# A change to a kernel

A Trainium2 kernel in Tile. Each change is traced through the code before it is run; then its result is given, and at the end why.

## The inputs

From the reference program:

~~~python
kernel_name = 'mk_decoder_postln_d1_seqx_r8_1e11f3'
~~~

The reference program's inputs, by name, type and shape:

~~~text
x: float32 [32, 64, 256]
ctx_512: float32 [32, 64, 64]
L0_attn_memory: float32 [256, 128]
L0_attn_Wq: float32 [1024, 256]
L0_attn_Wk: float32 [1024, 128]
L0_attn_Wv: float32 [1024, 128]
L0_attn_Wo: float32 [256, 1024]
L0_attn_log_beta: float32 [8]
L0_attn_g_state: float32 [256]
L0_attn_b_state: float32 [256]
L0_attn_g_mem: float32 [128]
L0_attn_b_mem: float32 [128]
L0_xattn_Wq: float32 [2048, 256]
L0_xattn_w_kc_q: float32 [16, 128, 192]
L0_xattn_w_kc_kv: float32 [16, 128, 64]
L0_xattn_W_qr: float32 [16, 192, 64]
L0_xattn_W_kr: float32 [16, 64, 64]
L0_xattn_Wo: float32 [256, 2048]
L0_ffn_weight: float32 [256, 256]
L0_ffn_scale_weight: float32 [256]
L0_ffn_bias: float32 [256]
~~~

## The kernel

This version passes the check below.

~~~python
from contextlib import ExitStack
import numpy as np
import concourse.bass as bass
import concourse.tile as tile
from concourse import mybir
from concourse.masks import make_identity
from concourse._compat import with_exitstack
F32 = mybir.dt.float32
AF = mybir.ActivationFunctionType
ALU = mybir.AluOpType
AX = mybir.AxisListType
PSUM = bass.MemoryType.PSUM
P = 128
NT = 2048
D = 256
NPAIR = NT // (2 * P)
H = 8
N = 256
MD = 128
STEPS = 3
NEWTON = 7
XG = 8
DC = 64
EPS = 1e-5
TOP = 8
NS = D + H
SLACK = 1e-3
STREAMS = 3
GUESS = (-0.472, 2.806)
@with_exitstack
def decoder_kernel(ctx: ExitStack, tc: tile.TileContext, t: dict, out: bass.AP):
    nc = tc.nc
    const = ctx.enter_context(tc.tile_pool(name="const", bufs=1))
    ps_s = ctx.enter_context(tc.tile_pool(name="ps_s", bufs=3, space=PSUM))
    ps_t = ctx.enter_context(tc.tile_pool(name="ps_t", bufs=2, space=PSUM))
    ps_m = ctx.enter_context(tc.tile_pool(name="ps_m", bufs=2, space=PSUM))
    ps_o = ctx.enter_context(tc.tile_pool(name="ps_o", bufs=1, space=PSUM))
    nc.scalar.add_instruction(
        mybir.InstLoadActFuncSet(
            name=nc.get_next_instruction_name(), engine=mybir.EngineType.Activation, ins=[], outs=[], act_func_set_id=6
        )
    )
    ident = const.tile([P, P], F32, name="ident")
    make_identity(nc, ident)
    eps = const.tile([P, 1], F32, name="eps")
    nc.gpsimd.memset(eps, EPS)
    one = const.tile([P, 1], F32, name="one")
    nc.gpsimd.memset(one, 1.0)
    first = const.tile([P, 2 * H, TOP], F32, name="first")
    nc.gpsimd.memset(first, 1.0)
    nc.gpsimd.memset(first[:, :, 0:1], 0.0)
    inv_k = const.tile([P, 1, TOP], F32, name="inv_k")
    rsq_k = const.tile([P, 1, TOP], F32, name="rsq_k")
    for k in range(TOP):
        nc.gpsimd.memset(inv_k[:, :, k : k + 1], 1.0 / (k + 1))
        nc.gpsimd.memset(rsq_k[:, :, k : k + 1], float(1.0 / np.sqrt(k + 1)))
    WK = const.tile([P, 2, H, N], F32, name="WK")
    VK = const.tile([P, 2, H, N], F32, name="VK")
    VO = const.tile([P, 2, H, NS], F32, name="VO")
    B = const.tile([P, 2, XG * P], F32, name="B")
    C = const.tile([P, XG, D], F32, name="C")
    fw = const.tile([P, 2, D], F32, name="fw")
    fb = const.tile([P, D], F32, name="fb")
    gb = const.tile([P, 2, 2], F32, name="gb")
    kvr = const.tile([P, NT // P, DC], F32, name="kvr")
    sums = const.tile([P, NPAIR, STEPS, 2, H], F32, name="sums")
    small = ctx.enter_context(tc.tile_pool(name="small", bufs=4))
    def ln_apply(dst, x2, n):
        st = small.tile([P, 2, 6], F32, tag="ln_st", name="ln_st")
        mv = small.tile([P, 2, 2], F32, tag="ln_mv", name="ln_mv")
        rs = small.tile([P, 2], F32, tag="ln_rs", name="ln_rs")
        tt = small.tile([P, 2], F32, tag="ln_tt", name="ln_tt")
        for j in range(n):
            nc.vector.bn_stats(st[:, j, :], x2[:, j, :])
            nc.vector.bn_aggr(mv[:, j, :], st[:, j, :])
        var = mv[:, 0:n, 1]
        rs, tt = rs[:, 0:n], tt[:, 0:n]
        nc.scalar.activation(rs, var, AF.Ln, bias=eps)
        nc.scalar.activation(rs, rs, AF.Exp, scale=-0.5)
        nc.vector.scalar_tensor_tensor(tt, var, EPS, rs, ALU.add, ALU.mult)
        nc.vector.scalar_tensor_tensor(tt, tt, -0.5, rs, ALU.mult, ALU.mult)
        nc.vector.scalar_tensor_tensor(rs, tt, 1.5, rs, ALU.add, ALU.mult)
        for j in range(n):
            nc.vector.tensor_scalar(
                dst[:, j, :], x2[:, j, :], mv[:, j, 0:1], rs[:, j : j + 1], ALU.subtract, ALU.mult
            )
    with tc.tile_pool(name="aprep", bufs=1) as ap1, tc.tile_pool(name="aload", bufs=3) as ap3:
        mem = ap1.tile([P, 2, MD], F32, name="mem")
        nc.sync.dma_start(mem, t["memory"].rearrange("(c p) d -> p c d", p=P))
        gbm = ap1.tile([P, 2], F32, name="gbm")
        nc.sync.dma_start(gbm[:, 0:1], t["g_mem"].rearrange("(p o) -> p o", o=1))
        nc.sync.dma_start(gbm[:, 1:2], t["b_mem"].rearrange("(p o) -> p o", o=1))
        hb = ap1.tile([P, H], F32, name="hb")
        nc.sync.dma_start(hb, t["log_beta"].partition_broadcast(P))
        for c in range(2):
            nc.scalar.dma_start(gb[:, c, 0:1], t["g_state"][c * P : (c + 1) * P].rearrange("(p o) -> p o", o=1))
            nc.scalar.dma_start(gb[:, c, 1:2], t["b_state"][c * P : (c + 1) * P].rearrange("(p o) -> p o", o=1))
        nc.scalar.activation(hb, hb, AF.Exp)
        nc.vector.tensor_scalar_mul(hb, hb, 0.5)
        mz = ap1.tile([P, 2, MD], F32, name="mz")
        ln_apply(mz, mem, 2)
        mnT = ap1.tile([P, N], F32, name="mnT")
        pt = ps_t.tile([P, 4, P], F32, tag="pt", name="pt_mem")
        for c in range(2):
            nc.tensor.transpose(pt[:, c, :], mz[:, c, :], ident)
        nc.vector.tensor_scalar(
            mnT, pt[:, 0:2, :].rearrange("p c n -> p (c n)"), gbm[:, 0:1], gbm[:, 1:2], ALU.mult, ALU.add
        )
        nc.gpsimd.memset(VO[:, :, :, D:NS], 0.0)
        for h in range(H):
            nc.gpsimd.memset(VO[:, :, h, D + h : D + h + 1], 1.0)
            wqv = ap3.tile([P, D + MD], F32, tag="wqv", name=f"wqv{h}")
            wk = ap3.tile([P, MD], F32, tag="wk", name=f"wk{h}")
            wo = ap3.tile([P, D], F32, tag="wo", name=f"wo{h}")
            rows = slice(h * P, (h + 1) * P)
            nc.sync.dma_start(wqv[:, 0:D], t["Wq"][rows, :])
            nc.sync.dma_start(wk, t["Wk"][rows, :])
            nc.sync.dma_start(wqv[:, D : D + MD], t["Wv"][rows, :])
            nc.sync.dma_start(wo, t["WoT"][rows, :])
            pg = ps_s.tile([P, 512], F32, tag="ps", name=f"pg{h}")
            nc.tensor.matmul(pg[:, 0 : D + MD], wk, wqv, start=True, stop=True)
            gp = ap3.tile([P, D + MD], F32, tag="gp", name=f"gp{h}")
            nc.scalar.copy(gp, pg[:, 0 : D + MD])
            pr = ps_m.tile([P, 512], F32, tag="pm", name=f"pr{h}")
            nc.tensor.matmul(pr[:, 0:N], gp[:, D : D + MD], mnT, start=True, stop=True)
            nc.tensor.matmul(pr[:, N : N + D], wqv[:, D : D + MD], wo, start=True, stop=True)
            ru = ap3.tile([P, N + D], F32, tag="ru", name=f"ru{h}")
            nc.scalar.activation(ru[:, 0:N], pr[:, 0:N], AF.Copy, scale=hb[:, h : h + 1])
            nc.scalar.copy(ru[:, N : N + D], pr[:, N : N + D])
            pk = ps_s.tile([P, 2, N], F32, tag="ps", name=f"pk{h}")
            for c in range(2):
                nc.tensor.matmul(pk[:, c, :], gp[:, c * P : (c + 1) * P], mnT, start=True, stop=True)
            nc.vector.tensor_scalar_mul(WK[:, :, h, :], pk, hb[:, h : h + 1])
            for c in range(2):
                last = small.tile([P, 1], F32, tag="last", name="last")
                pv = ps_m.tile([P, 512], F32, tag="pm", name=f"pv{h}_{c}")
                nc.tensor.matmul(pv, mnT[:, c * P : (c + 1) * P], ru, start=True, stop=True)
                nc.scalar.activation(last, pv[:, N - 1 : N], AF.Identity, scale=-1.0, bias=one)
                nc.vector.tensor_scalar(VK[:, c, h, :], pv[:, 0:N], last, None, ALU.add)
                nc.scalar.copy(VO[:, c, h, 0:D], pv[:, N : N + D])
        cs = ap1.tile([P, 2, DC], F32, tag="cs", name="cs")
        kv = ap1.tile([P, NT // P, DC], F32, tag="kv", name="kv")
        nc.gpsimd.dma_start(cs, t["rope"])
        nc.gpsimd.dma_start(kv, t["kv"].rearrange("(i p) d -> p i d", p=P))
        nc.gpsimd.dma_start(fw, t["fwT"].rearrange("(c p) o -> p c o", p=P))
        fs = ap1.tile([P, D], F32, name="fs")
        nc.gpsimd.dma_start(fs, t["fscale"].partition_broadcast(P))
        nc.gpsimd.dma_start(fb, t["fbias"].partition_broadcast(P))
        for c in range(2):
            nc.gpsimd.tensor_mul(fw[:, c, :], fw[:, c, :], fs)
        half = DC // 2
        wide = [P, NT // P, half]
        rot = ap1.tile([P, NT // P, DC], F32, tag="rot", name="rot")
        for a, b in ((0, half), (half, 0)):
            nc.gpsimd.tensor_mul(
                rot[:, :, a : a + half],
                kv[:, :, b : b + half],
                cs[:, 1:2, a : a + half].to_broadcast(wide),
            )
        nc.gpsimd.tensor_mul(kvr, kv, cs[:, 0:1, :].to_broadcast([P, NT // P, DC]))
        nc.gpsimd.tensor_add(kvr, kvr, rot)
    xload = ctx.enter_context(tc.tile_pool(name="xload", bufs=1))
    xp = ctx.enter_context(tc.tile_pool(name="xp", bufs=STREAMS + 1))
    wk2 = ctx.enter_context(tc.tile_pool(name="wk2", bufs=2))
    c4 = ctx.enter_context(tc.tile_pool(name="c4", bufs=4))
    sp = ctx.enter_context(tc.tile_pool(name="sp", bufs=STREAMS * H + 3))
    wp = ctx.enter_context(tc.tile_pool(name="wp", bufs=4))
    rp = ctx.enter_context(tc.tile_pool(name="rp", bufs=4))
    tp = ctx.enter_context(tc.tile_pool(name="tp", bufs=STREAMS))
    def prepare():
        for g in range(XG):
            wq = xload.tile([P, 2, D], F32, tag="xwq", name=f"xwq{g}")
            wc = xload.tile([96, 2, 2, P], F32, tag="xwc", name=f"xwc{g}")
            wr = xload.tile([64, 2, 192], F32, tag="xwr", name=f"xwr{g}")
            wkr = xload.tile([64, 2, DC], F32, tag="xwkr", name=f"xwkr{g}")
            wkv = xload.tile([P, 2, DC], F32, tag="xwkv", name=f"xwkv{g}")
            wo = xload.tile([P, 2, D], F32, tag="xwo", name=f"xwo{g}")
            rows = slice(g * 2 * P, (g + 1) * 2 * P)
            nc.sync.dma_start(wr, t["W_qrT"][g])
            nc.sync.dma_start(wkr, t["W_krT"][g])
            nc.sync.dma_start(wc, t["w_kc_qT"][g])
            nc.sync.dma_start(wq, t["xWq"][rows, :].rearrange("(h k) i -> k h i", k=P))
            nc.sync.dma_start(wkv, t["w_kc_kv"][2 * g : 2 * g + 2].rearrange("h k d -> k h d"))
            nc.sync.dma_start(wo, t["xWoT"][rows, :].rearrange("(h k) o -> k h o", k=P))
            pe = ps_m.tile([P, 512], F32, tag="pm", name=f"pe{g}")
            for h in range(2):
                for c in range(2):
                    at = (2 * h + c) * DC
                    nc.tensor.matmul(
                        pe[0:96, at : at + DC], wr[:, h, c * 96 : (c + 1) * 96], wkr[:, h, :], start=True, stop=True
                    )
            e_sb = xload.tile([96, 4, DC], F32, tag="xe", name=f"xe{g}")
            nc.scalar.copy(e_sb, pe[0:96, 0 : 4 * DC].rearrange("p (a d) -> p a d", d=DC))
            pf = ps_m.tile([P, 512], F32, tag="pm", name=f"pf{g}")
            for h in range(2):
                for c in range(2):
                    nc.tensor.matmul(
                        pf[:, h * DC : (h + 1) * DC], wc[:, h, c, :], e_sb[:, 2 * h + c, :], start=(c == 0), stop=(c == 1)
                    )
            f_sb = xload.tile([P, 2, DC], F32, tag="xf", name=f"xf{g}")
            nc.scalar.copy(f_sb, pf[:, 0 : 2 * DC].rearrange("p (a d) -> p a d", d=DC))
            pb = ps_m.tile([P, 512], F32, tag="pm", name=f"pb{g}")
            for c in range(2):
                for h in range(2):
                    at = (2 * c + h) * DC
                    nc.tensor.matmul(
                        pb[:, at : at + DC], wq[:, h, c * P : (c + 1) * P], f_sb[:, h, :], start=True, stop=True
                    )
            nc.vector.tensor_copy(
                B[:, :, g * P : (g + 1) * P], pb[:, 0 : 2 * P].rearrange("p (c d) -> p c d", d=P)
            )
            pc = ps_m.tile([P, 512], F32, tag="pm", name=f"pc{g}")
            for h in range(2):
                nc.tensor.matmul(pc[h * DC : (h + 1) * DC, 0:D], wkv[:, h, :], wo[:, h, :], start=True, stop=True)
            nc.scalar.copy(C[:, g, :], pc[:, 0:D])
            yield 8
    ROWS = 2 * H
    def row(name):
        return small.tile([P, ROWS], F32, tag=name, name=name)
    def scores(top, at, operands):
        ps = ps_s.tile([P, 2, N], F32, tag="ps", name="ps")
        for k in range(2):
            left, right = operands(k)
            for c in range(2):
                nc.tensor.matmul(ps[:, k, :], left[:, c, :], right[:, c, :], start=(c == 0), stop=(c == 1))
        s = sp.tile([P, 2, N], F32, tag="s", name="s")
        nc.scalar.copy(s, ps)
        for k in range(2):
            nc.vector.max(top[:, at + k, :], s[:, k, :])
        return s
    def guess(top):
        x1 = top[:, :, 0:1]
        y = tp.tile([P, ROWS, TOP], F32, tag="t_y", name="t_y")
        nc.vector.tensor_tensor(y, top, x1.to_broadcast([P, ROWS, TOP]), ALU.subtract)
        y2 = tp.tile([P, ROWS, TOP], F32, tag="t_y2", name="t_y2")
        nc.vector.tensor_mul(y2, y, y)
        m = tp.tile([P, ROWS, TOP], F32, tag="t_m", name="t_m")
        flat = lambda a: a.rearrange("p r k -> p (r k)")
        nc.vector.tensor_tensor_scan(flat(m), flat(first), flat(y), 0.0, ALU.mult, ALU.add)
        q = tp.tile([P, ROWS, TOP], F32, tag="t_q", name="t_q")
        nc.vector.tensor_tensor_scan(flat(q), flat(first), flat(y2), 0.0, ALU.mult, ALU.add)
        yield 0.8
        c1 = y2
        nc.vector.tensor_tensor(c1, m, inv_k.to_broadcast([P, ROWS, TOP]), ALU.mult)
        nc.vector.tensor_mul(m, m, c1)
        nc.vector.tensor_sub(m, m, q)
        nc.vector.tensor_scalar(m, m, 1.0, 1e-12, ALU.add, ALU.max)
        nc.scalar.activation(m, m, AF.Ln)
        nc.scalar.activation(m, m, AF.Exp, scale=0.5)
        yield 1.6
        nc.vector.tensor_tensor(m, m, rsq_k.to_broadcast([P, ROWS, TOP]), ALU.mult)
        nc.vector.tensor_sub(m, c1, m)
        nc.vector.tensor_tensor(m, m, y, ALU.min)
        tau = small.tile([P, ROWS, 1], F32, tag="tau8", name="tau8")
        nc.vector.tensor_reduce(tau, m, AX.X, ALU.max)
        d = row("d8")
        nc.vector.tensor_sub(d, y[:, :, TOP - 1], tau[:, :, 0])
        e = row("e8")
        nc.vector.tensor_scalar(e, d, GUESS[1], GUESS[0], ALU.mult, ALU.add)
        nc.vector.scalar_tensor_tensor(e, e, 0.0, d, ALU.max, ALU.mult)
        a = row("a0")
        nc.vector.scalar_tensor_tensor(a, tau[:, :, 0], -1.0, e, ALU.mult, ALU.subtract)
        yield 1.6
        return a
    def evaluate(s, bias, st):
        for j in range(2):
            for hp in range(H // 2):
                r = rp.tile([P, N, 2], F32, tag="r", name="r")
                for k in range(2):
                    at = j * H + 2 * hp + k
                    nc.scalar.activation(r[:, :, k], s[j][hp][:, k, :], AF.Relu, bias=bias[:, at : at + 1])
                nc.vector.bn_stats(st[:, j * (H // 2) + hp, :], r.rearrange("p n k -> p (n k)"))
                yield 0.8
    def norm(st):
        mean, m2 = st[:, :, 1:5:3], st[:, :, 2:6:3]
        f = small.tile([P, ROWS // 2, 2], F32, tag="f", name="f")
        nc.vector.scalar_tensor_tensor(f, mean, float(N), mean, ALU.mult, ALU.mult)
        nc.vector.tensor_add(f, f, m2)
        return mean, f
    def pairs(a):
        return a.rearrange("p (a k) -> p a k", k=2)
    def slope(mean, f, a):
        g = row("g")
        nc.vector.tensor_mul(pairs(g), mean, pairs(a))
        nc.vector.reciprocal(g, g)
        nc.vector.tensor_mul(pairs(g), f, pairs(g))
        lf = row("lf")
        nc.scalar.activation(pairs(lf), f, AF.Ln)
        e = row("e")
        nc.vector.scalar_tensor_tensor(e, lf, -1.0 / (2 * N), g, ALU.mult, ALU.mult)
        return g, e
    def threshold(s, top):
        x1 = top[:, :, 0]
        a = yield from guess(top)
        b = row("b")
        nc.vector.tensor_sub(b, a, x1)
        st = small.tile([P, ROWS // 2, 6], F32, tag="st", name="st")
        yield from evaluate(s, b, st)
        mean, f = norm(st)
        g0, e0 = slope(mean, f, a)
        yield 0.7
        ex = row("ex")
        nc.scalar.activation(ex, e0, AF.Exp)
        a1 = row("a1")
        nc.vector.tensor_mul(a1, a, ex)
        b = row("b")
        nc.vector.tensor_sub(b, a1, x1)
        w = row("w")
        nc.vector.scalar_tensor_tensor(w, e0, 1e-20, g0, ALU.add, ALU.mult)
        nc.vector.reciprocal(w, w)
        yield 0.7
        st = small.tile([P, ROWS // 2, 6], F32, tag="st", name="st")
        yield from evaluate(s, b, st)
        mean, f = norm(st)
        g1, e1 = slope(mean, f, a1)
        yield 0.7
        c = row("c")
        nc.vector.tensor_sub(c, g0, g1)
        nc.vector.tensor_mul(c, c, w)
        nc.vector.scalar_tensor_tensor(c, c, 0.5, e1, ALU.mult, ALU.mult)
        nc.vector.tensor_scalar(c, c, 0.5, -0.5, ALU.min, ALU.max)
        nc.vector.scalar_tensor_tensor(c, c, 1.0, e1, ALU.subtract, ALU.mult)
        h = row("h")
        nc.vector.scalar_tensor_tensor(h, c, 0.5, c, ALU.mult, ALU.mult)
        nc.vector.tensor_sub(h, h, c)
        nc.vector.scalar_tensor_tensor(h, h, 1.0, a1, ALU.add, ALU.mult)
        b = row("b")
        nc.vector.tensor_sub(b, h, x1)
        yield 1.4
        return b
    def threshold_long(s, top):
        x1 = top[:, :, 0]
        b = row("b")
        nc.vector.tensor_scalar(b, x1, -1.0, 1.0, ALU.mult, ALU.add)
        for it in range(NEWTON):
            st = small.tile([P, ROWS // 2, 6], F32, tag="st", name="st")
            yield from evaluate(s, b, st)
            mean, f = norm(st)
            d = row("d")
            rm = row("rm")
            nc.vector.reciprocal(pairs(rm), mean)
            if it == NEWTON - 1:
                nc.vector.tensor_scalar(pairs(d), f, 1.0, 0.5, ALU.subtract, ALU.mult)
            else:
                nc.scalar.activation(pairs(d), f, AF.Ln)
                nc.scalar.activation(d, d, AF.Exp, scale=0.5)
                nc.vector.tensor_sub(pairs(d), f, pairs(d))
            nc.vector.scalar_tensor_tensor(d, d, -1.0 / N, rm, ALU.mult, ALU.mult)
            new = row("b")
            nc.vector.tensor_add(new, b, d)
            b = new
            yield 1.0
        return b
    def weights(s, b, at):
        wT = wp.tile([P, 2, 2, P], F32, tag="wT", name="wT")
        for k in range(2):
            nc.vector.tensor_scalar(s[:, k, :], s[:, k, :], b[:, at + k : at + k + 1], 0.0, ALU.add, ALU.max)
        pt = ps_t.tile([P, 4, P], F32, tag="pt", name="pt_w")
        for k in range(2):
            for c in range(2):
                nc.tensor.transpose(pt[:, 2 * k + c, :], s[:, k, c * P : (c + 1) * P], ident)
        nc.scalar.activation(wT.rearrange("p h c n -> p (h c) n"), pt, AF.Square)
        return wT
    def transpose_pair(x2, name):
        pt = ps_t.tile([P, 4, P], F32, tag="pt", name=name)
        for c in range(2):
            for j in range(2):
                nc.tensor.transpose(pt[:, 2 * c + j, :], x2[:, j, c * P : (c + 1) * P], ident)
        return pt.rearrange("p (c j) n -> p c (j n)", c=2)
    def cross_tile(i, j, xT, y):
        kvd = wk2.tile([P, 2, DC], F32, tag="kvd", name="kvd")
        nc.gpsimd.tensor_copy(kvd, kvr[:, i : i + 1, :].to_broadcast([P, 2, DC]))
        bd = wk2.tile([P, 2, P], F32, tag="bd", name="bd")
        nc.gpsimd.memset(bd, 0.0)
        pt = ps_t.tile([P, 4, P], F32, tag="pt", name="pt_kv")
        nc.tensor.transpose(pt[:, 0, :], kvd.rearrange("p a d -> p (a d)"), ident)
        for a in range(2):
            rows = slice(a * DC, (a + 1) * DC)
            nc.vector.tensor_copy(bd[rows, :, rows], pt[rows, 0, :].rearrange("p (b l) -> p b l", b=2))
        pt = ps_t.tile([P, 4, P], F32, tag="pt", name="pt_bd")
        for b in range(2):
            nc.tensor.transpose(pt[:, b, :], bd[:, b, :], ident)
        kvbd = wk2.tile([P, 2, P], F32, tag="kvbd", name="kvbd")
        nc.scalar.copy(kvbd, pt[:, 0:2, :])
        yT = c4.tile([P, XG, P], F32, tag="c4", name="yT")
        for g in range(2):
            ps = ps_m.tile([P, 4, P], F32, tag="pm", name="py")
            for k in range(4):
                at = (4 * g + k) * P
                for c in range(2):
                    nc.tensor.matmul(
                        ps[:, k, :], B[:, c, at : at + P], xT[:, c, j * P : (j + 1) * P], start=(c == 0), stop=(c == 1)
                    )
            nc.scalar.copy(yT[:, 4 * g : 4 * g + 4, :], ps)
        e = c4.tile([P, 2 * XG, DC], F32, tag="c4", name="e")
        for g in range(2):
            ps = ps_m.tile([P, 4, P], F32, tag="pm", name="px")
            for k in range(4):
                for b in range(2):
                    rows = slice(b * DC, (b + 1) * DC)
                    nc.tensor.matmul(
                        ps[rows, k, :],
                        yT[:, 4 * g + k, rows],
                        bd[:, b, :],
                        start=True,
                        stop=True,
                    )
            psv = ps.rearrange("p k (h l) -> p (k h) l", h=2)
            mx = small.tile([P, 8, 1], F32, tag="xmx", name="xmx")
            nc.vector.tensor_reduce(mx, psv, AX.X, ALU.max)
            nc.vector.tensor_tensor(e[:, 8 * g : 8 * g + 8, :], psv, mx.to_broadcast([P, 8, DC]), ALU.subtract)
        nc.scalar.activation(e, e, AF.Exp)
        sm = small.tile([P, 2 * XG, 1], F32, tag="xsm", name="xsm")
        nc.vector.tensor_reduce(sm, e, AX.X, ALU.add)
        nc.vector.reciprocal(sm, sm)
        nc.gpsimd.tensor_mul(e, e, sm.to_broadcast([P, 2 * XG, DC]))
        yield 6
        ef = e.rearrange("p h l -> p (h l)")
        eT = c4.tile([P, XG, P], F32, tag="c4", name="eT")
        for g in range(2):
            pt = ps_t.tile([P, 4, P], F32, tag="pt", name="pt_e")
            for k in range(4):
                at = (4 * g + k) * P
                nc.tensor.transpose(pt[:, k, :], ef[:, at : at + P], ident)
            nc.scalar.copy(eT[:, 4 * g : 4 * g + 4, :], pt)
        cT = c4.tile([P, XG, P], F32, tag="c4", name="cT")
        for b in range(2):
            cols = slice(b * DC, (b + 1) * DC)
            pc = ps_m.tile([P, XG, DC], F32, tag="pm", name="pctx")
            nc.tensor.matmul(pc, kvbd[:, b, :], eT[:, :, cols], start=True, stop=True)
            nc.vector.tensor_copy(cT[:, :, cols], pc)
        po = ps_m.tile([P, D], F32, tag="pm", name="po_x")
        for g in range(XG):
            nc.tensor.matmul(po, cT[:, g, :], C[:, g, :], start=(g == 0), stop=(g == XG - 1))
        nc.vector.tensor_add(y[:, j, :], po, y[:, j, :])
        yield 6
    xv = t["x"].rearrange("(q j p) d -> q p j d", j=2, p=P)
    ov = out.rearrange("(q j p) d -> q p j d", j=2, p=P)
    HP = H // 2
    ITEMS = [(j, hp) for j in range(2) for hp in range(HP)]
    def pair(q, find):
        y = xp.tile([P, 2, D], F32, tag="x", name=f"x{q}")
        nc.sync.dma_start(y, xv[q])
        z = wk2.tile([P, 2, D], F32, tag="z", name=f"z{q}")
        ln_apply(z, y, 2)
        pt = transpose_pair(z, f"pt_z{q}")
        zT = wk2.tile([P, 2, 2 * P], F32, tag="xT", name=f"zT{q}")
        for c in range(2):
            nc.vector.tensor_scalar(zT[:, c, :], pt[:, c, :], gb[:, c, 0:1], gb[:, c, 1:2], ALU.mult, ALU.add)
        yield 4
        s = [[None] * HP, [None] * HP]
        top = tp.tile([P, ROWS, TOP], F32, tag="top", name="top")
        for j, hp in ITEMS:
            s[j][hp] = scores(
                top, j * H + 2 * hp, lambda k: (zT[:, :, j * P : (j + 1) * P], WK[:, :, 2 * hp + k, :])
            )
            yield 1.8
        for step in range(STEPS):
            b = yield from find(s, top)
            top = tp.tile([P, ROWS, TOP], F32, tag="top", name="top")
            ready = []
            po = None
            for n in range(len(ITEMS) + 1):
                if n < len(ITEMS):
                    j, hp = ITEMS[n]
                    ready.append(weights(s[j][hp], b, j * H + 2 * hp))
                if n == 0:
                    continue
                j, hp = ITEMS[n - 1]
                wT = ready.pop(0)
                if step < STEPS - 1:
                    s[j][hp] = scores(top, j * H + 2 * hp, lambda k: (wT[:, k], VK[:, :, 2 * hp + k, :]))
                    nc.gpsimd.tensor_copy(sums[:, q, step, j, 2 * hp : 2 * hp + 2], s[j][hp][:, :, N - 1])
                else:
                    if hp == 0:
                        po = ps_o.tile([P, NS], F32, tag="po", name="po_a")
                    for k in range(2):
                        for c in range(2):
                            nc.tensor.matmul(
                                po,
                                wT[:, k, c, :],
                                VO[:, c, 2 * hp + k, :],
                                start=(hp == 0 and k == 0 and c == 0),
                                stop=(hp == HP - 1 and k == 1 and c == 1),
                            )
                    if hp == HP - 1:
                        nc.vector.tensor_add(y[:, j, :], po[:, 0:D], y[:, j, :])
                        nc.vector.tensor_copy(sums[:, q, step, j, :], po[:, D:NS])
                yield 2.2
        ln_apply(y, y, 2)
        yield 2
        pt = transpose_pair(y, f"pt_x1{q}")
        xT = wk2.tile([P, 2, 2 * P], F32, tag="xT", name=f"x1T{q}")
        nc.scalar.copy(xT, pt)
        yield 2
        for j in range(2):
            yield from cross_tile(2 * q + j, j, xT, y)
        ln_apply(y, y, 2)
        yield 2
        pt = transpose_pair(y, f"pt_x2{q}")
        xT = wk2.tile([P, 2, 2 * P], F32, tag="xT", name=f"x2T{q}")
        nc.scalar.copy(xT, pt)
        for j in range(2):
            nc.gpsimd.tensor_add(y[:, j, :], y[:, j, :], fb)
            po = ps_m.tile([P, D], F32, tag="pm", name="po_f")
            for c in range(2):
                nc.tensor.matmul(po, xT[:, c, j * P : (j + 1) * P], fw[:, c, :], start=(c == 0), stop=(c == 1))
            nc.vector.tensor_add(y[:, j, :], po, y[:, j, :])
        o = wk2.tile([P, 2, D], F32, tag="z", name=f"o{q}")
        ln_apply(o, y, 2)
        nc.sync.dma_start(ov[q], o)
        yield 4
    def run(find, others):
        queue = list(range(NPAIR))
        running = [[18.0 * i, i, pair(queue.pop(0), find)] for i in range(STREAMS)]
        running += [[0.0, STREAMS + i, g] for i, g in enumerate(others)]
        while running:
            turn = min(running)
            try:
                turn[0] += next(turn[2])
            except StopIteration:
                if queue and turn[1] < STREAMS:
                    turn[2] = pair(queue.pop(0), find)
                else:
                    running.remove(turn)
    run(threshold, [prepare()])
    flat = sums.rearrange("p q s j h -> p (q s j h)")
    far = tp.tile([P, NPAIR * STEPS * ROWS], F32, tag="far", name="far", bufs=1)
    good = small.tile([P, 1], F32, tag="good", name="good")
    nc.vector.tensor_scalar(far, flat, 1.0 - SLACK, None, ALU.is_ge)
    nc.vector.scalar_tensor_tensor(far, flat, 1.0 + SLACK, far, ALU.is_le, ALU.mult)
    nc.vector.tensor_reduce(good, far, AX.X, ALU.add)
    pn = ps_m.tile([1, 1], F32, tag="pm", name="pn")
    nc.tensor.matmul(pn, good, one, start=True, stop=True)
    off = small.tile([1, 1], mybir.dt.int32, tag="off", name="off")
    nc.vector.tensor_scalar(off, pn, P * NPAIR * STEPS * ROWS - 0.5, None, ALU.is_le)
    again = nc.values_load(off[0:1, 0:1], min_val=0, max_val=1, skip_runtime_bounds_check_because="a comparison's result")
    with tc.If(again > 0):
        run(threshold_long, [])
def _arrays(a):
    f = np.ascontiguousarray
    xg = XG
    inv = (1.0 / np.float32(10000.0) ** (np.arange(0, DC, 2, dtype=np.float32) / np.float32(DC))).astype(np.float32)
    ang = np.arange(64, dtype=np.float32)[:, None] * inv[None, :]
    cos = np.repeat(np.cos(ang), 2, axis=-1)
    sin = np.repeat(np.sin(ang), 2, axis=-1)
    sin = np.concatenate([-sin[:, : DC // 2], sin[:, DC // 2 :]], axis=-1)
    rope = np.tile(np.stack([cos, sin], axis=1), (2, 1, 1)).astype(np.float32)
    return {
        "x": f(a["x"]).reshape(NT, D),
        "kv": f(a["ctx_512"]).reshape(NT, DC),
        "memory": f(a["L0_attn_memory"]),
        "Wq": f(a["L0_attn_Wq"]),
        "Wk": f(a["L0_attn_Wk"]),
        "Wv": f(a["L0_attn_Wv"]),
        "WoT": f(a["L0_attn_Wo"].T),
        "log_beta": f(a["L0_attn_log_beta"]),
        "g_state": f(a["L0_attn_g_state"]),
        "b_state": f(a["L0_attn_b_state"]),
        "g_mem": f(a["L0_attn_g_mem"]),
        "b_mem": f(a["L0_attn_b_mem"]),
        "xWq": f(a["L0_xattn_Wq"]),
        "w_kc_qT": f(a["L0_xattn_w_kc_q"].reshape(xg, 2, P, 2, 96).transpose(0, 4, 1, 3, 2)),
        "w_kc_kv": f(a["L0_xattn_w_kc_kv"]),
        "W_qrT": f(a["L0_xattn_W_qr"].reshape(xg, 2, 192, DC).transpose(0, 3, 1, 2)),
        "W_krT": f(a["L0_xattn_W_kr"].reshape(xg, 2, DC, DC).transpose(0, 3, 1, 2)),
        "xWoT": f(a["L0_xattn_Wo"].T),
        "fwT": f(a["L0_ffn_weight"].T),
        "fscale": f(a["L0_ffn_scale_weight"]),
        "fbias": f(a["L0_ffn_bias"]),
        "rope": f(rope),
    }
def kernel(**inputs):
    import concourse.bacc as _bacc
    from concourse.bass_utils import run_bass_kernel_spmd as _run
    nc = _bacc.Bacc("TRN2", target_bir_lowering=False, num_devices=1)
    arrays, args = {}, {}
    for name, a in _arrays({k: np.asarray(v) for k, v in inputs.items()}).items():
        arrays[f"in_{name}_dram"] = a
        args[name] = nc.dram_tensor(f"in_{name}_dram", a.shape, mybir.dt.from_np(a.dtype), kind="ExternalInput").ap()
    out = nc.dram_tensor("out_0_dram", (NT, D), F32, kind="ExternalOutput").ap()
    with tile.TileContext(nc) as tc:
        decoder_kernel(tc, args, out)
    r = _run(nc, [arrays], core_ids=[0])
    return np.asarray(r.results[0]["out_0_dram"]).reshape(32, 64, D)
~~~

## The check

Each version is built for the chip and then run in the instruction-level simulator with its race detector on. The run must end, and the outputs must be finite and agree with the reference within bounds. A version can fail by a data race, a semaphore race, a deadlock, NaN or inf, wrong values, a read of memory that it has not written, or a refusal by the build. The simulator fills memory that was never written with NaN and refuses most reads of bytes that still belong to an earlier tile. Tile gives a tile its slot at its first write; tiles of one tag take their slots in the order in which the code first writes them, while other ready work may be reordered; a deadlock over slots is found when the kernel is built. The race detector takes semaphore waits and drains, with what follows from them, as order. Queue order serves between TensorE's matmuls and transposes, except in the row-tile case below; on another engine it does not order a compute instruction's write after an earlier compute instruction's read, whatever the distance. It also counts as data races, when nothing orders them, two engines on one PSUM bank and 32-partition quadrant, reads included; two matmuls from different row tiles of one tiling mode into one bank and quadrant; and two Pool instructions in which different Q7 cores both read or both write the same 16 partitions, the cores being counted from each operand's start partition. A wait on an engine's compute instruction covers its earlier compute instructions. Most reads of SBUF or PSUM bytes last written under another tensor's name are refused, padding included.

## Change 1, to the kernel above

~~~diff
--- before.py
+++ after.py
@@ -18,7 +18,7 @@
 N = 256
 MD = 128
 STEPS = 3
-NEWTON = 7
+NEWTON = 10
 XG = 8
 DC = 64
 EPS = 1e-5
@@ -26,6 +26,8 @@
 NS = D + H
 SLACK = 1e-3
 STREAMS = 3
+OFFSET = 18.0
+SPREAD = 5.0
 GUESS = (-0.472, 2.806)
 @with_exitstack
 def decoder_kernel(ctx: ExitStack, tc: tile.TileContext, t: dict, out: bass.AP):
@@ -160,9 +162,9 @@
         nc.gpsimd.tensor_mul(kvr, kv, cs[:, 0:1, :].to_broadcast([P, NT // P, DC]))
         nc.gpsimd.tensor_add(kvr, kvr, rot)
     xload = ctx.enter_context(tc.tile_pool(name="xload", bufs=1))
-    xp = ctx.enter_context(tc.tile_pool(name="xp", bufs=STREAMS + 1))
+    xp = ctx.enter_context(tc.tile_pool(name="xp", bufs=STREAMS + 3))
     wk2 = ctx.enter_context(tc.tile_pool(name="wk2", bufs=2))
-    c4 = ctx.enter_context(tc.tile_pool(name="c4", bufs=4))
+    c4 = ctx.enter_context(tc.tile_pool(name="c4", bufs=3))
     sp = ctx.enter_context(tc.tile_pool(name="sp", bufs=STREAMS * H + 3))
     wp = ctx.enter_context(tc.tile_pool(name="wp", bufs=4))
     rp = ctx.enter_context(tc.tile_pool(name="rp", bufs=4))
@@ -438,7 +440,7 @@
     ov = out.rearrange("(q j p) d -> q p j d", j=2, p=P)
     HP = H // 2
     ITEMS = [(j, hp) for j in range(2) for hp in range(HP)]
-    def pair(q, find):
+    def pair(q, find, after):
         y = xp.tile([P, 2, D], F32, tag="x", name=f"x{q}")
         nc.sync.dma_start(y, xv[q])
         z = wk2.tile([P, 2, D], F32, tag="z", name=f"z{q}")
@@ -487,6 +489,8 @@
                         nc.vector.tensor_add(y[:, j, :], po[:, 0:D], y[:, j, :])
                         nc.vector.tensor_copy(sums[:, q, step, j, :], po[:, D:NS])
                 yield 2.2
+        after.append(rest(q, y))
+    def rest(q, y):
         ln_apply(y, y, 2)
         yield 2
         pt = transpose_pair(y, f"pt_x1{q}")
@@ -512,17 +516,22 @@
         yield 4
     def run(find, others):
         queue = list(range(NPAIR))
-        running = [[18.0 * i, i, pair(queue.pop(0), find)] for i in range(STREAMS)]
-        running += [[0.0, STREAMS + i, g] for i, g in enumerate(others)]
+        done = []
+        running = [[OFFSET * i, i, pair(queue.pop(0), find, done), 1.0] for i in range(STREAMS)]
+        running += [[0.0, STREAMS + i, g, 1.0] for i, g in enumerate(others)]
+        made = 100
         while running:
             turn = min(running)
             try:
-                turn[0] += next(turn[2])
+                turn[0] += next(turn[2]) * turn[3]
             except StopIteration:
                 if queue and turn[1] < STREAMS:
-                    turn[2] = pair(queue.pop(0), find)
+                    turn[2] = pair(queue.pop(0), find, done)
                 else:
                     running.remove(turn)
+            while done:
+                running.append([turn[0], made, done.pop(), SPREAD])
+                made += 1
     run(threshold, [prepare()])
     flat = sums.rearrange("p q s j h -> p (q s j h)")
     far = tp.tile([P, NPAIR * STEPS * ROWS], F32, tag="far", name="far", bufs=1)
~~~

### Trace

1. The diff, in order.
- `NEWTON` 7 to 10: trip count in `threshold_long` only.
- `OFFSET`, `SPREAD`: new constants 18.0 and 5.0.
- `xp` bufs 4 to 6 (tag `x`); `c4` bufs 4 to 3 (tag `c4`: `yT`, `e`, `eT`, `cT`).
- `pair(q, find, after)` ends with `after.append(rest(q, y))`. The tail becomes `rest(q, y)`, which touches tags `ln_*`, `xmx`, `xsm`, `pt`, `xT`, `kvd`, `bd`, `kvbd`, `c4`, `pm`, `x` and `z`.
- `run`: a fourth list element scales the yields, the list `done` holds new tails, and `made` counts from 100.

2. NEWTON. Each trip obtains `b`, `d`, `rm`, `st`, `f` from rotating tags. Three more trips keep the same lifetimes, and `it == NEWTON - 1` moves with the constant. This closes.

3. Space. A `x` tile is 2*256*4 = 2048 bytes per partition, so two more add 4096. A `c4` tile is 8*128*4 = 4096 bytes, and one is dropped. The net is zero, so SBUF space is not the question.

4. Python in `run`. Can `min(running)` compare generators? Ids are 0..2, 3, and 100 upward, all distinct, so comparison ends at the second element. Is a tail lost when its stream is removed? `while done:` runs in the same trip after the `except`, before `while running` is tested again. `turn[0]` is still readable after `remove`. This closes.

5. Time of a pair. The first yield is 4, and scores give 8*1.8 = 14.4. `guess` gives 0.8+1.6+1.6 = 4.0. The rest of `threshold` gives 6.4+0.7+0.7+6.4+0.7+1.4 = 16.3. The weights loop yields for n = 1..8: 17.6. A step is 37.9, three steps are 113.7, and a pair is 132.1. The first pairs end at 132.1 (q0), 150.1 (q1) and 168.1 (q2). At those times q3, q4 and q5 start.

6. Time of a tail started at T, with yields times 5. `ln_apply` is at T. `transpose_pair` and the write of `x1T` come at T+10. Cross j=0 has its first half at T+20 and its second at T+50. Cross j=1 has its first half at T+80 and its second at T+110. `ln_apply` is at T+140, and the final part with `o` at T+150.

7. `c4` with three slots. Can three tails be suspended holding `e`? The holds are T+20..T+50 and T+80..T+110. For q0: 152.1..182.1 and 212.1..242.1. For q1: 170.1..200.1 and 230.1..260.1. For q2: 188.1..218.1 and 248.1..278.1. At 188.1 only q1's `e` is held; at 212.1 only q2's; at 230.1 only q0's; at 248.1 only q1's. One held `e` plus `yT` and a new `e` makes three. On resumption the two `e` tiles and `eT` make three, and `cT` follows the last transpose that reads its own `e`. Taken alone, three slots suffice.

8. `xT`, two slots in `wk2`, used by `zT` in `pair` and `x1T`, `x2T` in `rest`. How long does `x1T` now live? It is written at T+10 by `nc.scalar.copy(xT, pt)`. It is last read by the `py` matmuls of cross j=1 at T+80 (`xT[:, c, j * P : (j + 1) * P]`). First writes in code order from q3 on are:
- zT3 at 132.1, last read by scores at 132.1+4+7*1.8 = 148.7;
- x1T0 at 142.1, last read at 212.1;
- zT4 at 150.1, last read at 166.7;
- x1T1 at 160.1, last read at 230.1;
- zT5 at 168.1;
- x1T2 at 178.1.

x1T1 finds x1T0 and zT4 live. It may wait for q4's remaining scores, whose operands do not hang on x1T1, so that wait can clear. Once x1T1 has its slot, x1T0 and x1T1 fill both.

9. zT5 then needs the release of x1T0 or x1T1, whose last readers are written at 212.1 and 230.1. Can other ready work reach those readers first? The readers at 212.1 feed q0's second `yT`, whose first write is in tag `c4`. Tag `c4` is first written in code order, and q2's `yT` was written in the code at 188.1. q2's `yT` is computed from x1T2 through the `py` matmuls, and x1T2 comes after zT5 in tag `xT`.

Could q0's `py` matmuls run without their `yT` copy? Their `ps` tile is tag `pm`, which is also ordered behind q2's `py`. That tile cannot be first written before x1T2 exists. The cycle is: zT5 waits for x1T0's release; x1T0's last reader waits behind q2's `py` in tag `pm`; q2's `py` waits for x1T2; x1T2 waits behind zT5. q1's readers at 230.1 are behind the same `py`, so x1T1 offers no way out.

10. Did this exist before the change? Earlier the tail ran inside its own stream with unscaled yields, and x1T lived from T+2 to T+16 (2 + 6 + 6 after the copy). With streams 18 apart, q0's x1T then had its last reader written at 148.1, before q1's tail began at 150.1. The stretch to 70 units brings the overlap.

11. Tag `x`, six slots. q6's `y` is first written at 264.2. q0's `y` is still used at 272.1 and 282.1, q1's until 300.1, q2's until 318.1, and q3, q4, q5 are live: six held and a seventh asked for. q6's `ln_apply(z, y, 2)` comes first in tags `ln_st` and `z`, ahead of q0's `ln_apply` at 272.1 and `o0` at 282.1. So q0's `y` cannot be released before q6's load, and q6's load waits for a release. This is a second, independent cycle.

12. Remaining places. The operands in `rest` are the same instructions on the same memories. `y` is passed by argument under its own tensor name, and `pair` wrote it before appending the tail. `fb`, `C`, `B`, `kvr` are written before any tail: `prepare()` spends 64 units, below 132.1. No new unwritten read or bank overlap appears.

13. Weighing. The lengthened `xT` lifetime against `bufs=2` closes a cycle at q5's start, and the seventh live `x` tile would close another at q6. Both follow from the order of first writes, which ready work cannot overtake, so they do not depend on the schedule. Slot cycles are found at build time, before any simulated value matters. The forecast is a deadlock over slots.

Verdict before the run: it deadlocks (chance of passing: 3 in 100).

### Result

The version deadlocked.

~~~text
DeadlockException: Deadlock detected!
Tile x6_6573 (needed by I-6574, InstDMACopy from kernel.py::445) is waiting for a slot of tag 'x' of pool 'xp' (bufs=6); all of that tag's slots are held by x0_468, x1_675, x2_960, x3_3192, x4_3547, x5_3957.
Tile zT5_3980 (needed by I-3981, InstTensorScalarPtr from kernel.py::451) is waiting for a slot of tag 'xT' of pool 'wk2' (bufs=2); all of that tag's slots are held by x1T0_3426, x1T1_3830.
Tile kvd_5658 (needed by I-5659, InstTensorCopy from kernel.py::374) is waiting for a slot of tag 'kvd' (without tag= or offset=, a tile's tag is its name) of pool 'wk2' (bufs=2); all of that tag's slots are held by kvd_4499, kvd_5162.
Tile bd_5660 (needed by I-5661, InstMemset from kernel.py::376) is waiting for a slot of tag 'bd' (without tag= or offset=, a tile's tag is its name) of pool 'wk2' (bufs=2); all of that tag's slots are held by bd_4501, bd_5164.
Tile pt_w_4308 (needed by I-4309, InstMatmult from kernel.py::363) is waiting for a slot of tag 'pt' of pool 'ps_t' (bufs=2); all of that tag's slots are held by pt_x12_4265, pt_z5_3975.
If the tiles on a line above must be live at the same time, raise bufs= for their tag or give some of them another tag.
  line 591, in kernel: with tile.TileContext(nc) as tc:
~~~

## Trying a fix

Steps 9 and 11 found it: zT5_3980 waits on x1T0_3426 and x1T1_3830, x6_6573 on x0_468. SPREAD 5.0 against 18.0 between streams is the fault. SBUF has under 2048 bytes left, so retiming must cure both tags, not another slot.

~~~diff
--- before.py
+++ after.py
@@ -27,6 +27,6 @@
 SLACK = 1e-3
 STREAMS = 3
-OFFSET = 18.0
-SPREAD = 5.0
+OFFSET = 44.0
+SPREAD = 2.5
 GUESS = (-0.472, 2.806)
 @with_exitstack
~~~

From a tail's start, x1T lives 5 to 40 and x2T comes at 75. Neighbouring zT live 44 to 60.6 and from 88, the next x1T 49 to 84: two xT at most. Tag x holds five. One suspended e leaves c4 enough. The new phases bring all three weights loops together: four wT, exactly bufs. Each g0 lives 8.5 units against offsets 6.1 and 12.2, so g stays under four. Space is unchanged; passing is likely. Chance of passing: 88 in 100.

The patched version passed the check.

The run confirms that the build finds no slot cycle and that the outputs agree; it was not run on a chip. The patch cures the fault: tails still run beside later pairs and beside each other. It gives up half of `SPREAD` and the 18-unit stagger of the streams. Neither constant was tested alone. Tag `xT` keeps `bufs=2`, so retuning either constant calls for a new count there and in the other rotating tags.

## Why change 1 failed

The deciding rule is in the check's text: tiles of one tag are first written in the order in which the code writes them. A tile that waits for a slot therefore holds back every later first write in its tag, including one that a slot's last reader depends on. The same rule decides tag `x`. Before the change each tail stayed in its own stream with unscaled yields, so a stream loaded its next `y` only after its tail had ended.

On a chip. The build stops while the instructions are being ordered, so no program exists and nothing reaches a chip.

The trace in hindsight. Steps 8 and 9 decided it, and the message bears out the pair they predicted. The cycle in step 9 runs through `pm`; the message names no `pm` tile, but reports blockages in `pt`, `kvd` and `bd` that the trace left out. Step 11's shortage of `x` slots also appears; whether it would deadlock alone was not run. The patched version lacks it: q0 and q1 last use their `y` at 207.1 and 251.1, before `x6` at 264.2. Its `c4` depth stayed 3 and it passed with overlapping tails, though at a smaller spread, so step 7's count for `SPREAD = 5.0` remains not run.

To carry over. When a change reorders or stretches generator turns, list the first write and last reader of each rotating tag in the new code order. Check that the last reader of at least one held slot does not itself stand, through any chain of tags and data, behind the tile waiting for a slot of that tag.
